# A change to a kernel

A Trainium2 kernel in raw Bass. Each change is traced through the code before it is run; then its result is given, and at the end why.

## The inputs

From the reference program:

~~~python
kernel_name = 'mk_adaln_d4_jaxref_r8_5e1dcc'
~~~

The reference program's inputs, by name, type and shape:

~~~text
L0_attn_hidden_states: float32 [4, 512, 256]
L0_attn_conv_w: float32 [8192, 1, 4]
L0_attn_w_qkv: float32 [256, 8192]
L0_attn_w_z: float32 [256, 4096]
L0_attn_w_b: float32 [256, 32]
L0_attn_w_a: float32 [256, 32]
L0_attn_w_out: float32 [4096, 256]
L0_attn_dt_bias: float32 [32]
L0_attn_A_log: float32 [32]
L0_attn_norm_w: float32 [128]
L0_ffn_gate_w: float32 [16, 256]
L0_ffn_w1: bfloat16 [16, 176, 256]
L0_ffn_w2: bfloat16 [16, 256, 176]
L0_ffn_w3: bfloat16 [16, 176, 256]
L0_ffn_sw1: bfloat16 [352, 256]
L0_ffn_sw2: bfloat16 [256, 352]
L0_ffn_sw3: bfloat16 [352, 256]
L0_c: float32 [4, 256]
L0_wmod: float32 [256, 1536]
L1_attn_wq: float32 [256, 3072]
L1_attn_wkv_a: float32 [256, 128]
L1_attn_kv_norm_w: float32 [64]
L1_attn_wkv_b: float32 [64, 4096]
L1_attn_wo: float32 [2048, 256]
L1_ffn_wq_gate: int32 [704, 256]
L1_ffn_s_gate: float32 [704]
L1_ffn_wq_up: int32 [704, 256]
L1_ffn_s_up: float32 [704]
L1_ffn_wq_down: int32 [256, 704]
L1_ffn_s_down: float32 [256]
L1_c: float32 [4, 256]
L1_wmod: float32 [256, 1536]
L2_attn_Wq_w: float32 [256, 256]
L2_attn_Wq_b: float32 [256]
L2_attn_Wo_w: float32 [256, 256]
L2_attn_Wo_b: float32 [256]
L2_attn_rms_w: float32 [256]
L2_ffn_select_weight: float32 [8, 256, 8]
L2_ffn_select_mean_diff: float32 [8, 256]
L2_ffn_imp_center: float32 [8]
L2_ffn_imp_slope: float32 [8]
L2_ffn_lora_update: float32 [8, 256, 8]
L2_ffn_lora_degen: float32 [8, 256, 8]
L2_ffn_bias_w: float32 [8, 256]
L2_ffn_debias_w: float32 [8, 256]
L2_c: float32 [4, 256]
L2_wmod: float32 [256, 1536]
L3_attn_Wq: float32 [256, 256]
L3_attn_Wk: float32 [256, 256]
L3_attn_Wv: float32 [256, 256]
L3_attn_Wo: float32 [256, 256]
L3_ffn_W1: float32 [1024, 256]
L3_ffn_W2: float32 [256, 1024]
L3_ffn_W3: float32 [1024, 256]
L3_c: float32 [4, 256]
L3_wmod: float32 [256, 1536]
~~~

## The kernel

This version passes the check below. Parts that the changes do not touch are left out, as marked.

~~~python
from contextlib import ExitStack
import numpy as np
import concourse.bass as bass
from concourse import mybir
ALU = mybir.AluOpType
ACT = mybir.ActivationFunctionType
AX_X = mybir.AxisListType.X
F32 = mybir.dt.float32
BF16 = mybir.dt.bfloat16
# ... lines 10 to 15 stand in the diff
NEG = -1.0e30
KH, RPH, DH = 16, 2, 128
GROUPS = 2 + RPH
TAPS = 4
EXPERTS, EHID, SHID = 16, 176, 352
# ... lines 21 to 29 left out
def after(eng, sem, count):
    if count > 0:
        eng.wait_ge(sem, count)
# ... lines 33 to 36 left out
class Phase:
# ... lines 38 to 42 left out
    def sb(self, name, shape, dt=F32):
        return self.ctx.enter_context(self.nc.sbuf_tensor(f"{self.name}_{name}", shape, dt))
    def sem(self, name):
        s = self.ctx.enter_context(self.nc.semaphore(f"{self.name}_{name}"))
        self.sems.append(s)
        return s
# ... lines 49 to 56 left out
    def __exit__(self, *e):
        return self.ctx.__exit__(*e)
class Core:
    def __init__(self, nc, ctx, dram):
        self.nc, self.dram = nc, dram
# ... lines 62 to 68 stand in the diff
        self.gt = sb("mask_gt", [P, P])
        self.neglt = sb("mask_neglt", [P, P])
        self.causal = sb("mask_causal", [P, P])
        self.blockneg = sb("mask_block", [P, P])
        self.hmask = sb("head_mask", [P, P // DK2])
# ... lines 74 to 76 left out
        self.ones = sb("ones", [P, P])
        self.nhalf = sb("nhalf", [P, 2 * NB * NC])
        self.phalf = sb("phalf", [P, NB * NC])
        self.bank = [ctx.enter_context(nc.psum_tensor(f"bank{i}", [P, 512], F32)) for i in range(8)]
def setup(k):
    nc, d = k.nc, k.dram
    with Phase(nc, "setup") as ph:
        loaded = ph.sem("loaded")
        consts = ph.sem("consts")
        with nc.Block() as block:
            @block.sync
            def _(sp):
                sp.dma_start(k.x[:, :, :, :], d["x"].rearrange("b (t p) d -> p b t d", p=P)).then_inc(loaded, 16)
                for i, m in enumerate((k.ident, k.le, k.gt, k.neglt, k.causal, k.blockneg)):
                    sp.dma_start(m[:, :], d["masks"][i]).then_inc(loaded, 16)
                sp.dma_start(k.hmask[:, :], d["head_mask"]).then_inc(loaded, 16)
                sp.wait_ge(loaded, 16 * 8)
            @block.vector
            def _(dve):
                dve.memset(k.ones[:, :], 1.0).then_inc(consts, 1)
                dve.memset(k.nhalf[:, :], -0.5).then_inc(consts, 1)
                dve.memset(k.phalf[:, :], 0.5).then_inc(consts, 1)
                dve.wait_ge(loaded, 16 * 8)
# ... lines 100 to 172 stand in the diff
    NT = NB * NC
    with Phase(nc, f"ln{layer}{half}") as ph:
        st = ph.sb("stats", [P, NT, 6])
        mv = ph.sb("mv", [P, NT, 2])
        ve = ph.sb("var_eps", [P, NT])
# ... lines 178 to 189 stand in the diff
                    dve.bn_stats(st[:, t, :], k.x[:, t // NC, t % NC, :]).then_inc(stats, 1)
                for t in range(NT):
                    dve.wait_ge(stats, t + 1)
                    dve.bn_aggr(mv[:, t, :], st[:, t, :]).then_inc(aggr, 1)
                dve.wait_ge(aggr, NT)
                dve.tensor_scalar(ve[:, :], mv[:, :, 1], 1.0e-5, None, ALU.add).then_inc(vare, 1)
                dve.wait_ge(rs, 1)
                for t in range(NT):
                    after(dve, turned, t - 3)
                    dve.tensor_scalar(xn[:, t % 4, :], k.x[:, t // NC, t % NC, :], mv[:, t, 0:1], rstd[:, t:t + 1],
                                      ALU.subtract, ALU.mult).then_inc(normed, 1)
            @block.gpsimd
            def _(pool):
                pool.wait_ge(vare, 1)
                pool.tensor_tensor(rstd[:, :], ve[:, :], k.nhalf[:, 0:NT], ALU.pow).then_inc(rs, 1)
                if fill:
                    fill(pool)
            @block.tensor
            def _(pe):
                for t in range(NT):
                    b, c = t // NC, t % NC
                    if c == 0:
                        after(pe, kept, KD * (b - 1))
                    pe.wait_ge(normed, t + 1)
                    for f in range(KD):
                        last = pe.transpose(k.bank[2 * f + b % 2][:, c * P:(c + 1) * P], xn[:, t % 4, f * P:(f + 1) * P],
                                            k.ident[:, :])
                    last.then_inc(turned, 1)
            @block.scalar
            def _(act):
                for b in range(NB):
# ... lines 221 to 228 stand in the diff
        g = k.gate[:, half, b, :] if isinstance(b, int) else k.gate[:, half, bass.ds(b, 1), :].rearrange("p o d -> p (o d)")
        dve.tensor_tensor(tmp[:, i, :, :], banks[i][:, :].rearrange("p (t d) -> p t d", t=2), mask_bc(g, 2),
                          ALU.mult).then_inc(tmp_s, 1)
    for i in range(2):
        xs = k.x[:, b, 2 * i:2 * i + 2, :] if isinstance(b, int) else \
# ... lines 234 to 236 left out
def finish(k):
    nc = k.nc
    with Phase(nc, "finish") as ph:
        stored = ph.sem("stored")
        with nc.Block() as block:
            @block.sync
            def _(sp):
                sp.dma_start(k.dram["out"].rearrange("b (t p) d -> p b t d", p=P), k.x[:, :, :, :]).then_inc(stored, 16)
                sp.wait_ge(stored, 16)
def delta_gates(k, gates, rates):
    nc, d = k.nc, k.dram
    H = KH * RPH
    with Phase(nc, "gates") as ph:
# ... lines 250 to 259 left out
        loaded, proj, taken, rate_s = ph.sem("loaded"), ph.sem("proj"), ph.sem("taken"), ph.sem("rate")
        step, expd, sums, exps = ph.sem("step"), ph.sem("expd"), ph.sem("sums"), ph.sem("exps")
        sig, ex_s, turned, row_s, stored = (ph.sem(n) for n in ("sig", "ex", "turned", "row", "stored"))
        flat = lambda t: t[:, :, :, :].rearrange("p h c b -> p (h c b)")
        with nc.Block() as block:
            @block.sync
            def _(sp):
                sp.dma_start(w[:, :, :], d["L0_wba"].rearrange("(k p) n -> p k n", p=P)).then_inc(loaded, 16)
                sp.dma_start(rows[:, 0, :], d["L0_attn_dt_bias"].partition_broadcast(P)).then_inc(loaded, 16)
                sp.dma_start(rows[:, 1, :], d["L0_attn_A_log"].partition_broadcast(P)).then_inc(loaded, 16)
                sp.wait_ge(row_s, 2)
                out = rates.rearrange("k j c (b t) -> (k j c b) t", b=NB)
                sp.dma_start(out[0:4 * P].rearrange("(m p) t -> p m t", p=P), exT[:, :, :]).then_inc(stored, 16)
                sp.dma_start(out[4 * P:], exT[0:RPH * NC * NB, 0, :]).then_inc(stored, 16)
                sp.wait_ge(stored, 32)
            @block.tensor
            def _(pe):
# ... lines 277 to 285 left out
                g = gates[:, :, 0, :, :].rearrange("p h c b -> p h (c b)")
                for i, m in enumerate((k.le, k.gt, k.ones)):
# ... lines 288 to 292 left out
                last.then_inc(turned, 1)
            @block.scalar
            def _(act):
# ... lines 296 to 300 left out
                act.activation(ex[:, :, :, :].rearrange("p h c b -> p h (c b)"),
                               gates[:, :, 0, :, :].rearrange("p h c b -> p h (c b)"), ACT.Exp).then_inc(ex_s, 1)
                for i in range(3):
                    act.wait_ge(sums, i + 1)
                    act.activation(gates[:, :, 2 + i, :, :].rearrange("p h c b -> p h (c b)"),
                                   k.bank[4 + i][:, :].rearrange("p (h c) -> p h c", h=H), ACT.Exp).then_inc(exps, 1)
                act.wait_ge(taken, 2 * NB)
                act.activation(gates[:, :, 1, :, :], gates[:, :, 1, :, :], ACT.Sigmoid).then_inc(sig, 1)
            @block.vector
            def _(dve):
                for b in range(NB):
                    dve.wait_ge(proj, b + 1)
                    bank = k.bank[b][:, 0:NC * 2 * H].rearrange("p (c h) -> p h c", h=2 * H)
                    dve.tensor_copy(gates[:, :, 1, :, b], bank[:, 0:H, :]).then_inc(taken, 1)
# ... lines 315 to 340 left out
                link(dve.tensor_scalar(gates[:, :, 0, :, :].rearrange("p h c b -> p h (c b)"),
# ... lines 342 to 344 left out
                dve.wait_ge(turned, 1)
# ... lines 346 to 348 left out
def delta_heads(k):
    with Phase(k.nc, "delta") as ph:
        gates = ph.sb("gates", [P, (KH + 1) * RPH, 5, NC, NB])
        rates = k.nc.dram_tensor("delta_rates", (KH + 1, RPH, NC, NB * P), F32).ap()
        delta_gates(k, gates[:, 0:KH * RPH, :, :, :], rates)
        with Phase(k.nc, "dh") as p2:
            delta_pipeline(k, p2, gates, rates)
# ... lines 356 to 366 left out
def delta_pipeline(k, ph, gates, rates):
    nc, d = k.nc, k.dram
    sb, sem = ph.sb, ph.sem
# ... lines 370 to 406 left out
    bank = k.bank
# ... lines 408 to 420 left out
    def turned(q, n):
        return 2 * NC * max(q, 0) + n
    def raw(q, n):
# ... lines 424 to 457 left out
        for kk in range(KD):
            last = pe.matmul(pj_bank(n), w[:, kk, :], k.hT[:, kk, n % NB, :], start=(kk == 0), stop=(kk == KD - 1))
        last.then_inc(s["t_pj"], 1)
    def project_z(pe, q, m):
        if m == 0:
            pe.wait_ge(s["v_cv"], count(q, V_ITEMS))
        elif m == 4:
            pe.wait_ge(s["a_sq"], turned(q, NC))
# ... lines 466 to 473 left out
    def turn_kq(pe, q, n):
# ... lines 475 to 480 left out
        after(pe, s["a_sq"], turned(q, n) if n % NC or q < 0 else 0)
# ... lines 482 to 661 left out
    def tap(act, q, n):
# ... lines 663 to 670 left out
        act.activation(raw(q, n), pj_bank(n), ACT.Copy, scale=taps(n)[:, TAPS - 1:TAPS]).then_inc(s["a_pj"], 1)
    def silu(act, q, n):
        N = count(q, n)
        act.wait_ge(s["v_cv"], N + 1)
        act.activation(raw(q, n), raw(q, n), ACT.Silu).then_inc(s["a_si"], 1)
    def silu_z(act, q, m):
# ... lines 677 to 679 left out
        act.activation(out, bank[PJ_B][:, :], ACT.Silu).then_inc(s["a_z"], 1)
    def squares(act, q, n):
        par, N = (q + 1) % 2, turned(q, n)
        act.wait_ge(s["t_kq"], N + 1)
        if n < NC - 1:
            act.activation(kt[:, par, n, :, :], b4(PJ_B), ACT.Copy)
# ... lines 686 to 689 left out
    def v_scaled(act, t, j):
# ... lines 691 to 696 left out
        for b in range(NB):
            last = act.activation(vs[j][:, b, :], bank[B_AUX][:, b * P:(b + 1) * P], ACT.Copy,
                                  scale=vsc[:, par, c, b:b + 1])
        last.then_inc(h["a_vs"], 1)
    def power(act, t, i, j):
# ... lines 702 to 706 left out
        for o in range(2):
            for half in halves:
                last = act.activation(out[half, :, o, half], src[halves[o], :, half], ACT.Copy)
        last.then_inc(h["a_pb"], 1)
    def power_c(act, t, i, j):
        h = hs[j]
        act.wait_ge(h["t_ct"], 6 * t + i)
        act.activation(cw[j][:, 0, :, :], square(j)[:, :, 0, :], ACT.Copy).then_inc(h["a_c"], 1)
    def z_copy(act, t, j):
# ... lines 716 to 719 left out
        act.activation(zz[j][:, :, :], b4(B_REC[j]), ACT.Copy).then_inc(h["a_zs"], 1)
    def w_copy(act, t, j):
        act.wait_ge(hs[j]["t_w"], t + 1)
        after(act, s["t_wo"], t)
        act.activation(ww[j][:, :, :], b4(B_REC[j]), ACT.Copy).then_inc(hs[j]["a_w"], 1)
# ... lines 725 to 731 left out
    def y_copy(act, t, j):
        q, a = t // NC, t % NC
        act.wait_ge(hs[j]["t_yt"], t + 1)
        if a > 1:
            act.wait_ge(s["v_ss"], turned(q, NC if a == 2 else 2 * NC))
        act.activation(ww[j][:, :, :], b4(B_REC[j]), ACT.Copy).then_inc(hs[j]["a_yt"], 1)
    def scalar_stage(act, t):
        q, a = t // NC, t % NC
        for i in range(6):
# ... lines 741 to 758 left out
            if i == 1:
# ... lines 760 to 764 left out
                if a == 2: silu(act, q, 12)
# ... lines 766 to 768 left out
                if a == 0: silu(act, q, 0)
# ... lines 770 to 776 left out
            if i == 2:
                if a == 0: silu(act, q, 1)
                power_c(act, t, 3, 0)
                if a == 0:
                    tap(act, q, 4)
                    silu(act, q, 2)
# ... lines 783 to 843 left out
    def key_vectors(dve, q):
        par, n = (q + 1) % 2, max(q, 0)
        dve.wait_ge(s["v_ss"], turned(q, NC))
# ... lines 847 to 857 left out
    def query_vectors(dve, q):
        par, n = (q + 1) % 2, max(q, 0)
        dve.wait_ge(s["v_ss"], turned(q, 2 * NC))
# ... lines 861 to 890 left out
        for half in halves:
# ... lines 892 to 905 left out
        for half in halves:
# ... lines 907 to 955 left out
    def normed(dve, t, j):
# ... lines 957 to 1129 left out
        def _(pe):
            pe.wait_ge(s["kq_in"], 32)
            for n in range(V_ITEMS, ITEMS):
                project(pe, -1, n)
            for n in range(2 * NC):
                turn_kq(pe, -1, n)
            kk_prod(pe, -1)
            qk_prod(pe, -1)
        @block.scalar
        def _(act):
            act.wait_ge(s["kq_in"], 32)
            for n in range(V_ITEMS, ITEMS):
                tap(act, -1, n)
                silu(act, -1, n)
            act.wait_ge(s["init_s"], len(zeroed))
            for n in range(2 * NC):
                squares(act, -1, n)
# ... lines 1147 to 1160 left out
        def _(pool):
            for v in zeroed:
                pool.memset(v[tuple([slice(None)] * len(v.shape))], 0.0).then_inc(s["init_s"], 1)
            pool.memset(kq[:, 1, :, :, S - P:], 0.0)
            pool.memset(gates[:, KH * RPH:, :, :, :], 0.0)
            pool.wait_ge(s["init_s"], len(zeroed))
            next_gates(pool, -1, 0)
            for j in HEADS: injected(pool, -1, j)
            value_scale(pool, -1)
            query_scale(pool, -1)
# ... lines 1171 to 1204 left out
            def _(pe):
                for t in range(STAGES):
                    tensor_stage(pe, t)
            @block.scalar
            def _(act):
                for t in range(STAGES):
                    scalar_stage(act, t)
            @block.vector
            def _(dve):
                for t in range(STAGES):
                    vector_stage(dve, t)
            @block.gpsimd
            def _(pool):
                for t in range(STAGES):
                    pool_stage(pool, t, kh)
# ... lines 1220 to 1222 left out
        def _(pe):
            for j in HEADS: v_turn(pe, 0, j)
            for f in (ks, z_prod, w_prod, x_prod, qs, pu, y_turn):
                for j in HEADS: f(pe, 0, j)
            for j in HEADS: w_out(pe, 0, j, more=False)
        @block.scalar
        def _(act):
            for f in (v_scaled, z_copy, w_copy, mean_sq, y_copy):
                for j in HEADS: f(act, 0, j)
        @block.vector
        def _(dve):
            for f in (rhs, zeta, q_state, output, normed):
                for j in HEADS: f(dve, 0, j)
            collect(dve, 0)
        @block.gpsimd
        def _(pool):
            rms(pool, 0)
# ... lines 1240 to 1245 left out
        sl = ph.sb("silu", [P, 2, S])
# ... lines 1247 to 1251 left out
        bank = k.bank
# ... lines 1253 to 1279 left out
                def _(act):
                    for n in range(pair):
                        m = n % tiles
                        act.wait_ge(up_s, n + 1)
                        after(act, hid_s if not weights else prod_s, n - 1)
                        sc = silu_scale[:, m:m + 1] if silu_scale is not None else 1.0
                        act.activation(sl[:, n % 2, :], bank[n % 2][:, :], ACT.Silu, scale=sc).then_inc(silu_s, 1)
# ... lines 1287 to 1312 left out
def experts(k):
# ... lines 1314 to 1316 left out
    with Phase(nc, "moe") as ph:
        w13 = ph.sb("w13", [P, KD, 2, NH0 * P], BF16)
        w2 = ph.sb("w2", [P, NH0, D])
        spread = ph.sb("spread", [P, NH0 * P], BF16)
        hs = ph.sb("h_split", [P, 3, KD, NB, S], BF16)
        shT = ph.sb("sharesT", [P, NB, S], BF16)
        with Phase(nc, "route") as p2:
# ... lines 1324 to 1334 left out
            loaded, gw_in, w2_in, w2_s, cst = (p2.sem(n) for n in ("loaded", "gw_in", "w2_in", "w2", "cst"))
            sco, sig, top, keys, mark = (p2.sem(n) for n in ("sco", "sig", "top", "keys", "mark"))
            st, shr, turned, kept = (p2.sem(n) for n in ("st", "shr", "turned", "kept"))
# ... lines 1338 to 1340 left out
            part = lambda j, i: hs[:, j, :, 2 * i:2 * i + 2, :].rearrange("p k b n -> p k (b n)")
            bankb = lambda i: k.bank[1 + i][:, :].bitcast(BF16)
            def loads(sp):
# ... lines 1344 to 1350 left out
                def _(sp):
                    sp.wait_ge(loaded, 32)
# ... lines 1353 to 1384 left out
                def _(pool):
                    pool.memset(key[:, :, :], -1.0).then_inc(zero, 1)
                    pool.memset(shs[:, :, :], 0.0).then_inc(zero, 1)
                    pool.wait_ge(zero, 2)
                    pool.memset(shs[:, :, 96:97], 1.0).then_inc(zero, 1)
# ... lines 1390 to 1439 left out
        for kk in range(KD):
# ... lines 1441 to 1444 left out
def quantised_mlp(k):
    nc, d = k.nc, k.dram
    with Phase(nc, "qmlp") as ph:
# ... lines 1448 to 1451 left out
        sd = ph.sb("s_down", [P, D])
        su = ph.sb("s_hidden", [P, 2, NH1])
        loaded, made = ph.sem("loaded"), ph.sem("made")
        def loads(sp):
# ... lines 1456 to 1462 left out
            def _(dve):
                dve.wait_ge(loaded, 64)
                dve.tensor_scalar(w[:, :, :, :].rearrange("p k g n -> p (k g n)"), wi[:, :, :, :].rearrange("p k g n -> p (k g n)"),
                                  -128.0, None, ALU.add).then_inc(made, 1)
                dve.tensor_scalar(dw[:, :, :], di[:, :, :], -128.0, None, ALU.add).then_inc(made, 1)
                dve.wait_ge(made, 2)
                dve.tensor_tensor(dw[:, :, :], dw[:, :, :], mask_bc(sd[:, :], NH1), ALU.mult).then_inc(made, 1)
        ph.clear()
        gated_mlp(k, "qmlp_run", NH1, float_up(k, w), dw, silu_scale=su[:, 0, :], up_scale=su[:, 1, :])
def hadamard_mlp(k):
    nc, d = k.nc, k.dram
    with Phase(nc, "hmlp") as ph:
        w = ph.sb("w", [P, KD, 2, HID3])
        dw = ph.sb("dw", [P, NH3, D])
        with Phase(nc, "fwht") as p2:
            va = p2.sb("va", [P, KD, HID3])
            vb = p2.sb("vb", [P, KD, HID3])
            w2_in, up_in, stage, turned, kept = (p2.sem(n) for n in ("w2_in", "up_in", "stage", "turned", "kept"))
            steps = HID3.bit_length() - 1
            def loads(sp):
# ... lines 1483 to 1485 left out
            with nc.Block() as block:
                @block.sync
                def _(sp):
                    sp.wait_ge(up_in, 16)
                @block.vector
                def _(dve):
                    dve.wait_ge(w2_in, 16)
                    for i in range(steps):
                        h = 1 << i
                        src, dst = (va, vb) if i % 2 == 0 else (vb, va)
                        s4 = src[:, :, :].rearrange("p k (n a h) -> p (k n) a h", a=2, h=h)
                        d4 = dst[:, :, :].rearrange("p k (n a h) -> p (k n) a h", a=2, h=h)
                        after(dve, stage, 2 * i)
                        dve.tensor_tensor(d4[:, :, 0, :], s4[:, :, 0, :], s4[:, :, 1, :], ALU.add).then_inc(stage, 1)
                        dve.tensor_tensor(d4[:, :, 1, :], s4[:, :, 0, :], s4[:, :, 1, :], ALU.subtract).then_inc(stage, 1)
                @block.tensor
                def _(pe):
                    pe.wait_ge(stage, 2 * steps)
                    src = va if steps % 2 == 0 else vb
                    for m in range(NH3):
                        for kk in range(KD):
                            last = pe.transpose(k.bank[m // 2][:, (m % 2) * D + kk * P:(m % 2) * D + (kk + 1) * P],
                                                src[:, kk, m * P:(m + 1) * P], k.ident[:, :])
                        if m % 2:
                            last.then_inc(turned, 1)
                @block.scalar
                def _(act):
                    for i in range(NH3 // 2):
                        act.wait_ge(turned, i + 1)
                        act.activation(dw[:, 2 * i:2 * i + 2, :].rearrange("p m n -> p (m n)"), k.bank[i][:, :], ACT.Copy,
                                       scale=HID3 ** -0.5).then_inc(kept, 1)
            p2.clear()
        gated_mlp(k, "hmlp_run", NH3, float_up(k, w), dw)
def attend(k, tag, heads, group, qT, kT, values, oT, blocks=None):
    nc = k.nc
    with Phase(nc, tag) as ph:
# ... lines 1522 to 1531 left out
        turned, kept, summed, out = (ph.sem(n) for n in ("turned", "kept", "summed", "out"))
# ... lines 1533 to 1536 left out
        bank = k.bank
# ... lines 1538 to 1543 left out
        with nc.Block() as block:
# ... lines 1545 to 1586 left out
            def _(dve):
# ... lines 1588 to 1618 left out
                def scale(h, t):
# ... lines 1620 to 1642 left out
                def _(pool):
                    for h, t in tiles:
                        n = NC * h + t
                        pool.wait_ge(share, n + 1)
                        ev = inner(row(h, t))
                        pool.tensor_tensor(ev, ev, row_bc(bc[:, 1, n % 2, 0:keys(t) // BLOCK], BLOCK), ALU.mult)\
                            .then_inc(scaled, 1)
# ... lines 1650 to 1678 left out
def project_out(k, tag, b, groups, oT, wo, bias=None):
# ... lines 1680 to 1686 left out
            def _(pe):
                for t in range(NC):
                    for g in range(groups):
                        last = pe.matmul(k.bank[t // 2][:, (t % 2) * D:(t % 2 + 1) * D], oT[:, g, t * P:(t + 1) * P],
                                         wo[:, g, :], start=(g == 0), stop=(g == groups - 1))
                    if t % 2:
                        last.then_inc(done, 1)
            @block.vector
            def _(dve):
                dve.wait_ge(done, 2)
                src = [k.bank[0], k.bank[1]]
                if bias is not None:
                    for i in range(2):
                        v = y[:, 2 * i:2 * i + 2, :]
                        dve.tensor_tensor(v, bias[:, 2 * i:2 * i + 2, :],
                                          k.bank[i][:, :].rearrange("p (t d) -> p t d", t=2), ALU.add).then_inc(bias_s, 1)
                    dve.wait_ge(bias_s, 2)
                    src = [y[:, 2 * i:2 * i + 2, :].rearrange("p t d -> p (t d)") for i in range(2)]
                add_gated(dve, k, 0, b, src, tmp, tmp_s, out_s, 0)
        ph.clear()
def latent_attention(k):
    nc, d = k.nc, k.dram
    HG = 2
    with Phase(nc, "mla") as ph:
# ... lines 1711 to 1717 left out
        with Phase(nc, "absorb") as p2:
# ... lines 1719 to 1722 left out
            loaded, q_s, v_s, kept = (p2.sem(n) for n in ("loaded", "q", "v", "kept"))
            def loads(sp):
# ... lines 1725 to 1762 left out
        raw = ph.sb("raw", [P, NC, P])
# ... lines 1764 to 1774 left out
            def _(dve):
                dve.memset(vp[:, :, :, :], 0.0).then_inc(zero, 1)
        ph.clear()
        SC = float(np.float32((DN + DR) ** -0.5))
        with nc.Fori(0, NB) as b:
            with Phase(nc, "mla_prep") as p2:
                names = "ht kv raw sq sse rs nrm nw rot rots lat kt ktt vps qa qx qn qs qc qd".split()
                s = {n: p2.sem(n) for n in names}
                with nc.Block() as block:
# ... lines 1784 to 1810 left out
                    def _(act):
# ... lines 1812 to 1824 left out
                        for i in range(2):
                            act.activation(vp[:, i, :, i * RANK:(i + 1) * RANK], kv[:, :, 0:RANK], ACT.Copy).then_inc(s["vps"], 1)
                    @block.gpsimd
                    def _(pool):
                        pool.wait_ge(s["sse"], 1)
                        pool.tensor_tensor(ss[:, 2, :], ss[:, 1, :], k.nhalf[:, 0:NC], ALU.pow).then_inc(s["rs"], 1)
                        pool.wait_ge(s["raw"], 1)
# ... lines 1832 to 1881 left out
def rotary_prep(k, w, keys, vtok):
    nc, d = k.nc, k.dram
    G = P // DK2
    with Phase(nc, "rot_prep") as ph:
# ... lines 1886 to 1897 left out
        biased, gated, added, spread = (ph.sem(n) for n in ("biased", "gated", "added", "spread"))
        bank = k.bank
        with nc.Block() as block:
            @block.sync
            def _(sp):
                for b in range(NB):
                    sp.wait_ge(rotated, b + 1)
                    for i in range(HPG):
                        for odd in range(2):
                            dst = keys[32 * i:32 * i + DK2, b * HPG:(b + 1) * HPG, :].rearrange("p (g o) n -> p o g n", o=2)
                            head = HPG * odd + i
                            sp.dma_start(dst[:, odd, :, :], kr[head * DK2:(head + 1) * DK2, b, :, :]).then_inc(spread, 16)
                sp.wait_ge(spread, 16 * 2 * HPG * NB)
# ... lines 1911 to 1945 left out
            def _(act):
                for s in range(NB + 1):
                    if s < NB:
                        for i in range(2):
# ... lines 1950 to 1952 left out
                            act.activation(htok[:, s % 2, 2 * i:2 * i + 2, :].rearrange("p t d -> p (t d)"), bank[i][:, :],
                                           ACT.Copy).then_inc(tok, 1)
# ... lines 1955 to 1959 left out
                    if s > 0:
# ... lines 1961 to 1966 left out
                        for i in range(2 * KD):
# ... lines 1968 to 1970 left out
                            act.activation((q if i < KD else qsw)[:, b % 2, i % KD, :], bank[4 + i][:, :], ACT.Identity,
                                           bias=w["bq"][:, i:i + 1]).then_inc(qe, 1)
                        for i in range(2):
                            act.wait_ge(vt, 2 * b + i + 1)
                            act.activation(vtok[:, b, 2 * i:2 * i + 2, :].rearrange("p t d -> p (t d)"), bank[2 + i][:, :],
                                           ACT.Copy).then_inc(vts, 1)
# ... lines 1977 to 2012 left out
def rotary_attend(k, w, keys, vtok, values):
    nc = k.nc
    with Phase(nc, "rot_att") as ph:
# ... lines 2016 to 2021 left out
        scored, maxed, turned, shifted = (ph.sem(n) for n in ("scored", "maxed", "turned", "shifted"))
        scoredT, expd, masked, weighed = (ph.sem(n) for n in ("scoredT", "expd", "masked", "weighed"))
        normed, projected, gated, added = (ph.sem(n) for n in ("normed", "projected", "gated", "added"))
        logs, inverted, ready, zero = (ph.sem(n) for n in ("logs", "inverted", "ready", "zero"))
        bank = k.bank
# ... lines 2027 to 2048 left out
        with nc.Block() as block:
            @block.tensor
            def _(pe):
# ... lines 2052 to 2067 left out
                def turn_max(G):
# ... lines 2069 to 2072 left out
                    last.then_inc(turned, 1)
# ... lines 2074 to 2104 left out
                def project(b):
                    pe.wait_ge(normed, 2 * HPG * (b + 1))
# ... lines 2107 to 2130 left out
            def _(dve):
# ... lines 2132 to 2141 left out
                def shift(G):
                    dve.wait_ge(turned, G + 1)
# ... lines 2144 to 2146 left out
                def normalise(G):
# ... lines 2148 to 2150 left out
                    for i in range(2):
                        at = g % 2 * HALF + 32 * i
                        dve.tensor_tensor(oT[at:at + 32, b % 2, g // 2, :], bank[7][i * HALF:i * HALF + 32, :],
                                          rec[i * HALF + 32:(i + 1) * HALF, G % 2, :], ALU.mult).then_inc(normed, 1)
                def add_out(b):
                    for i in range(2):
# ... lines 2157 to 2159 left out
                        dve.tensor_tensor(tmp[:, i, :, :], ring(("out", b, i))[:, :].rearrange("p (t d) -> p t d", t=2),
                                          mask_bc(k.gate[:, 0, b, :], 2), ALU.mult).then_inc(gated, 1)
# ... lines 2162 to 2175 left out
            def _(act):
                def exponent(G, n):
# ... lines 2178 to 2181 left out
                    act.activation(e[:, G % 2 * HPG + i, at:at + width], ring(("exp", G, st, i))[:, 0:width], ACT.Exp,
                                   scale=DK2 ** -0.5).then_inc(expd, 1)
                def invert(G):
                    act.wait_ge(weighed, G + 1)
                    after(act, normed, 2 * (G - 1))
# ... lines 2187 to 2189 left out
                    for i in range(2):
                        own_rec = rec[i * HALF + 32:(i + 1) * HALF, G % 2, :]
                        act.wait_ge(logs, 2 * G + i + 1)
                        act.activation(own_rec, own_rec, ACT.Exp, scale=-1.0).then_inc(inverted, 1)
# ... lines 2194 to 2203 left out
            def _(pool):
# ... lines 2205 to 2214 left out
                for G in range(NG):
                    if G % HPG == 2 and 2 <= G // HPG + 1 < NB:
                        space(G // HPG + 1)
                    for i in range(HPG):
                        pool.wait_ge(expd, nth(G, 1, i))
                        ev = e[:, G % 2 * HPG + i, 0:1024].rearrange("p (a n) -> p a n", a=2)[:, :, 0:P]
                        pool.affine_select(ev, ev, [[0, 2], [1, P]], ALU.is_ge, 0.0, channel_multiplier=-1).then_inc(masked, 1)
                    for i in range(HPG):
                        pool.wait_ge(expd, nth(G, 2, i))
                        ev = e[:, G % 2 * HPG + i, 896:1152].rearrange("p (a n) -> p a n", a=2)
                        pool.affine_select(ev, ev, [[0, 2], [1, P]], ALU.is_ge, 0.0, channel_multiplier=-1).then_inc(masked, 1)
        ph.clear()
def rotary_attention(k):
    nc, d = k.nc, k.dram
    with Phase(nc, "rot") as ph:
# ... lines 2230 to 2234 left out
        loaded, filled = ph.sem("loaded"), ph.sem("filled")
        def loads(sp):
# ... lines 2237 to 2240 left out
        def fill(pool):
# ... lines 2242 to 2244 left out
            for i in range(2):
                ones = values[:, :, :, :, :].rearrange("p r t (h a) n -> p (r t h) a n", a=2)\
                    [:, :, i, 32 + i * DK2:32 + (i + 1) * DK2]
                pool.memset(ones, 1.0).then_inc(filled, 1)
        layernorm(k, 2, 0, loads, fill)
        with nc.Block() as block:
            @block.sync
            def _(sp):
                sp.wait_ge(loaded, 112)
# ... lines 2254 to 2256 left out
def block_prepare(k, w, keys, queries, values):
    nc = k.nc
    with Phase(nc, "blk_prep") as ph:
        projected, evicted, vproj, vkept = (ph.sem(n) for n in ("projected", "evicted", "vproj", "vkept"))
        bank = k.bank
        with nc.Block() as block:
# ... lines 2263 to 2282 left out
            def _(dve):
                for b in range(NB):
                    for n in range(2 * HPG):
                        dve.wait_ge(projected, 2 * HPG * b + n + 1)
                        if n < HPG:
                            dve.tensor_tensor(keys[:, b * HPG + n, :], bank[n][:, :], w["own"][:, :], ALU.add)\
                                .then_inc(evicted, 1)
                        else:
                            dve.scalar_tensor_tensor(queries[:, b * HPG + n - HPG, :], bank[n][:, :], DK2 ** -0.5,
                                                     w["seen"][:, :], ALU.mult, ALU.add).then_inc(evicted, 1)
            @block.scalar
            def _(act):
                for b in range(NB):
                    for i in range(2):
                        act.wait_ge(vproj, 2 * b + i + 1)
                        act.activation(values[:, b, 2 * i:2 * i + 2, :, :].rearrange("p t h n -> p (t h n)"), bank[i][:, :],
                                       ACT.Copy).then_inc(vkept, 1)
        ph.clear()
def block_attend(k, w, keys, queries, values):
# ... lines 2302 to 2304 left out
    with Phase(nc, "blk_att") as ph:
# ... lines 2306 to 2311 left out
        scored, maxed, turned, shifted = (ph.sem(n) for n in ("scored", "maxed", "turned", "shifted"))
# ... lines 2313 to 2316 left out
        bank = k.bank
# ... lines 2318 to 2332 left out
        for n, u in enumerate(users):
# ... lines 2334 to 2350 left out
        with nc.Block() as block:
            @block.tensor
            def _(pe):
# ... lines 2354 to 2369 left out
                def turn_max(G):
# ... lines 2371 to 2374 left out
                    last.then_inc(turned, 1)
# ... lines 2376 to 2443 left out
            def _(dve):
                def maximum(G, st):
                    for i in range(HPG):
                        dve.wait_ge(scored, nth(G, HPG * st + i))
                        after(dve, turned, G - 1)
# ... lines 2449 to 2455 left out
                def shift(G):
                    dve.wait_ge(turned, G + 1)
# ... lines 2458 to 2468 left out
                def add_out(b):
                    for i in range(2):
# ... lines 2471 to 2473 left out
                        dve.tensor_tensor(tmp[:, i, :, :], ring(("out", b, i))[:, :].rearrange("p (t d) -> p t d", t=2),
                                          mask_bc(k.gate[:, 0, b, :], 2), ALU.mult).then_inc(gated, 1)
# ... lines 2476 to 2489 left out
            def _(act):
# ... lines 2491 to 2498 left out
                def take(G):
                    act.wait_ge(summed, G + 1)
                    after(act, shared, G - HPG + 1)
                    act.activation(sums[:, G % HPG, :], bank[7][:, :], ACT.Copy).then_inc(taken, 1)
                def log_sums(b):
                    act.wait_ge(taken, HPG * (b + 1))
                    act.activation(sums[:, :, :], sums[:, :, :], ACT.Ln, bias=w["lift"][:, 0:1]).then_inc(logs, 1)
# ... lines 2506 to 2514 left out
            def _(pool):
                def clear_corners(t, done, upto, G, at, n):
                    for i in range(HPG):
                        pool.wait_ge(upto, nth(G, HPG * n + i))
                        ev = t[:, i, at:at + (1024 if n == 1 else 2 * P)].rearrange("p (a n) -> p a n", a=2)[:, :, 0:P]
                        pool.affine_select(ev, ev, [[0, 2], [1, P]], ALU.is_ge, 0.0, channel_multiplier=-1).then_inc(done, 1)
# ... lines 2521 to 2526 left out
def block_attention(k):
    nc, d = k.nc, k.dram
    with Phase(nc, "blk") as ph:
# ... lines 2530 to 2533 left out
        loaded = ph.sem("loaded")
        with Phase(nc, "blk_in") as p2:
            for n, s in (("wkq", [P, KD, 2 * HPG, P]), ("wv", [P, KD, D]), ("own", [P, S]), ("seen", [P, S])):
                w[n] = p2.sb(n, s)
            def loads(sp):
# ... lines 2539 to 2542 left out
            layernorm(k, 3, 0, loads)
            with nc.Block() as block:
                @block.sync
                def _(sp):
                    sp.wait_ge(loaded, 128)
# ... lines 2548 to 2550 left out
def low_rank_update(k):
    nc, d = k.nc, k.dram
    N, R = LN_N, LN_N * LN_S
    with Phase(nc, "lora") as ph:
# ... lines 2555 to 2568 left out
        gt = ph.sb("gate", [P, NC, N])
# ... lines 2570 to 2576 left out
        loaded, made = ph.sem("loaded"), ph.sem("made")
        def loads(sp):
# ... lines 2579 to 2584 left out
        layernorm(k, 2, 1, loads)
        with nc.Block() as block:
            @block.vector
            def _(dve):
                dve.memset(neg[:, :], -1.0).then_inc(made, 1)
                dve.memset(key[:, :, :], -1.0).then_inc(made, 1)
                dve.memset(bb[:, :, :], 0.0).then_inc(made, 1)
                dve.wait_ge(loaded, 96)
                for kk in range(KD):
                    dve.tensor_tensor(shared[:, kk, :].rearrange("p (n s) -> p n s", s=LN_S),
                                      wu[:, kk, :].rearrange("p (n s) -> p n s", s=LN_S), row_bc(md[:, kk, :], LN_S), ALU.mult).then_inc(made, 1)
        ph.clear()
        names = "ht tk tok pr df nn ssq sco st sig top keys mark pick bt btc out tmp fin".split()
        with nc.Fori(0, NB) as b:
            with Phase(nc, "lora_run") as p2:
                s = {n: p2.sem(n) for n in names}
                pr_bank = k.bank[2][:, :].rearrange("p (t n) -> p t n", t=NC)
                with nc.Block() as block:
# ... lines 2603 to 2627 left out
                    def _(act):
                        for i in range(2):
                            act.wait_ge(s["tk"], i + 1)
                            act.activation(htok[:, 2 * i:2 * i + 2, :].rearrange("p t d -> p (t d)"), k.bank[i][:, :], ACT.Copy)\
# ... lines 2632 to 2643 left out
                        act.activation(bT[:, :, :].rearrange("p t n -> p (t n)"), k.bank[3][:, :], ACT.Copy).then_inc(s["btc"], 1)
# ... lines 2645 to 2688 left out
                        dve.tensor_tensor(y[:, :, :], y[:, :, :], htok[:, :, :], ALU.add).then_inc(s["fin"], 1)
                        dve.wait_ge(s["fin"], 4)
                        add_gated(dve, k, 1, b, [y[:, 2 * i:2 * i + 2, :].rearrange("p t d -> p (t d)") for i in range(2)],
                                  tmp, s["tmp"], s["fin"], 0)
                p2.clear()
# ... lines 2694 to 2710 stand in the diff
def program(nc, dram, upto=None):
    with ExitStack() as ctx:
        k = Core(nc, ctx, dram)
        for name, stage in stages():
            stage(k)
# ... lines 2716 to 2718 left out
def constants(bf16):
# ... lines 2720 to 2741 left out
    scale = f32((DN + DR) ** -0.5)
    c["rope1_q"] = scale * np.stack([np.tile(np.concatenate([-sin, sin], 1).T, (2, 1)), np.tile(cos.T, (4, 1))], 1)
# ... lines 2744 to 2750 left out
    spread = np.zeros((P, NH0 * P), np.float32)
    for part in range(3):
        spread[32 * part:32 * part + EXPERTS] = e == np.arange(EXPERTS)[:, None]
    spread[96:97] = e == EXPERTS
    c["spread"] = spread.astype(bf16)
    return c
def layout(x):
# ... lines 2758 to 2764 left out
    for l in range(4):
        o[f"L{l}_cT"] = t(x[f"L{l}_c"].T)
        o[f"L{l}_wmod"] = x[f"L{l}_wmod"]
# ... lines 2768 to 2832 left out
def kernel(**inputs):
# ... lines 2834 to 2838 left out
    dram = {n[3:]: nc.dram_tensor(n, a.shape, mybir.dt.from_np(a.dtype), kind="ExternalInput").ap()
            for n, a in arrays.items()}
    dram["out"] = nc.dram_tensor("out", (NB, S, D), F32, kind="ExternalOutput").ap()
# ... lines 2842 to 2844 left out
~~~

## The check

Each version is built for the chip and then run in the instruction-level simulator with its race detector on. The run must end, and the outputs must be finite and agree with the reference within bounds. A version can fail by a data race, a semaphore race, a deadlock, NaN or inf, wrong values, a read of memory that it has not written, or a refusal by the build. The simulator fills memory that was never written with NaN and refuses most reads of bytes that still belong to an earlier tile.

## Change 1, to the kernel above

~~~diff
--- before.py
+++ after.py
@@ -10,6 +10,7 @@
 I32 = mybir.dt.int32
 P = 128
 NB, S, D = 4, 512, 256
+LAYERS = 4
 NC = S // P
 KD = D // P
 HALF = P // 2
@@ -62,7 +63,8 @@
         sb = lambda n, s, dt=F32: ctx.enter_context(nc.sbuf_tensor(n, s, dt))
         self.x = sb("x_res", [P, NB, NC, D])
         self.gate = sb("gate", [P, 2, NB, D])
-        self.mod = sb("mod", [P, 4, KD, NB])
+        self.mod = sb("mod", [P, LAYERS, 4, KD, NB])
+        self.later = nc.dram_tensor("later_gates", (LAYERS - 1, 2, P, NB, D), F32).ap()
         self.hT = sb("hT", [P, KD, NB, S])
         self.ident = sb("ident", [P, P])
         self.le = sb("mask_le", [P, P])
@@ -100,73 +102,100 @@
                 for half, full in ((k.ident_h, k.ident), (k.causal_h, k.causal), (k.blockneg_h, k.blockneg)):
                     dve.tensor_copy(half[:, :], full[:, :]).then_inc(consts, 1)
         ph.clear()
-def modulation(k, layer):
+def modulations(k, later):
     nc, d = k.nc, k.dram
-    with Phase(nc, f"mod{layer}") as ph:
-        cT = ph.sb("cT", [P, KD, NB])
-        w = ph.sb("w", [P, KD, 6 * D])
-        cbc = ph.sb("cbc", [P, KD, NB, P])
-        size = ph.sb("size", [P, 2, 2, 2 * D])
-        side = ph.sb("side", [P, 2, 2, 2 * D])
-        loaded, silu, spread = ph.sem("loaded"), ph.sem("silu"), ph.sem("spread")
-        mods, gates, kept = ph.sem("mods"), ph.sem("gates"), ph.sem("kept")
-        size_s, side_s = ph.sem("size"), ph.sem("side")
+    with Phase(nc, "mod") as ph:
+        cT = ph.sb("cT", [P, LAYERS, KD, NB])
+        w = ph.sb("w", [P, 2, KD, 6 * D])
+        cbc = ph.sb("cbc", [P, LAYERS, KD, NB, P])
+        raw = ph.sb("raw", [P, 4, 2 * D])
+        side = ph.sb("side", [P, 4, 2 * D])
+        gate = ph.sb("gate", [P, 2, 2, NB, D])
+        c_in, w_in, silu, spread = ph.sem("c_in"), ph.sem("w_in"), ph.sem("silu"), ph.sem("spread")
+        mods, mods_kept = ph.sem("mods"), ph.sem("mods_kept")
+        gates, raw_s, side_s = ph.sem("gates"), ph.sem("raw"), ph.sem("side")
+        size_s, gates_kept, stored = ph.sem("size"), ph.sem("gates_kept"), ph.sem("stored")
         parts = (0, 1, 3, 4)
+        mod_bank = lambda l: k.bank[5 + l % 2]
+        gate_of = lambda l: k.gate if l == 0 else gate[:, l % 2]
         with nc.Block() as block:
             @block.sync
             def _(sp):
-                sp.dma_start(cT[:, :, :], d[f"L{layer}_cT"].rearrange("(k p) b -> p k b", p=P)).then_inc(loaded, 16)
-                sp.dma_start(w[:, :, :], d[f"L{layer}_wmod"].rearrange("(k p) n -> p k n", p=P)).then_inc(loaded, 16)
+                for l in range(LAYERS):
+                    sp.dma_start(cT[:, l, :, :], d[f"L{l}_cT"].rearrange("(k p) b -> p k b", p=P)).then_inc(c_in, 16)
+                for l in range(LAYERS):
+                    if l > 1:
+                        sp.wait_ge(gates, 4 * (l - 1))
+                    sp.dma_start(w[:, l % 2, :, :], d[f"L{l}_wmod"].rearrange("(k p) n -> p k n", p=P)).then_inc(w_in, 16)
+                for l in range(1, LAYERS):
+                    sp.wait_ge(gates_kept, 4 * (l + 1))
+                    sp.dma_start(later[l - 1].rearrange("g p b d -> p g b d"), gate_of(l)).then_inc(stored, 16)
+                sp.wait_ge(stored, 16 * (LAYERS - 1))
             @block.scalar
             def _(act):
-                act.wait_ge(loaded, 32)
-                act.activation(cT[:, :, :], cT[:, :, :], ACT.Silu).then_inc(silu, 1)
+                act.wait_ge(c_in, 16 * LAYERS)
+                act.activation(cT[:, :, :, :], cT[:, :, :, :], ACT.Silu).then_inc(silu, 1)
                 act.wait_ge(silu, 1)
-                for kk in range(KD):
-                    for b in range(NB):
-                        last = act.activation(cbc[:, kk, b, :], k.ones[:, :], ACT.Copy, scale=cT[:, kk, b:b + 1])
-                last.then_inc(spread, 1)
+                def broadcast(l):
+                    for kk in range(KD):
+                        for b in range(NB):
+                            last = act.activation(cbc[:, l, kk, b, :], k.ones[:, :], ACT.Copy,
+                                                  scale=cT[:, l, kk, b:b + 1])
+                    last.then_inc(spread, 1)
+                broadcast(0)
+                for l in range(LAYERS):
+                    if l + 1 < LAYERS:
+                        broadcast(l + 1)
+                    for n in range(4):
+                        act.wait_ge(gates, 4 * l + n + 1)
+                        after(act, gates_kept, 4 * (l - 1) + n + 1)
+                        act.activation(raw[:, n, :], k.bank[1 + n][:, :], ACT.Copy, scale=4.0).then_inc(raw_s, 1)
             @block.tensor
             def _(pe):
-                pe.wait_ge(loaded, 32)
-                pe.wait_ge(silu, 1)
-                for i, part in enumerate(parts):
-                    for f in range(KD):
-                        for kk in range(KD):
-                            last = pe.matmul(k.bank[0][:, (i * KD + f) * NB:(i * KD + f + 1) * NB],
-                                             w[:, kk, part * D + f * P:part * D + (f + 1) * P], cT[:, kk, :],
-                                             start=(kk == 0), stop=(kk == KD - 1))
-                last.then_inc(mods, 1)
-                pe.wait_ge(spread, 1)
-                for g, part in enumerate((2, 5)):
-                    for b in range(NB):
-                        for kk in range(KD):
-                            last = pe.matmul(k.bank[1 + 2 * g + b // 2][:, (b % 2) * D:(b % 2 + 1) * D],
-                                             cbc[:, kk, b, :], w[:, kk, part * D:(part + 1) * D],
-                                             start=(kk == 0), stop=(kk == KD - 1))
-                        if b % 2:
-                            last.then_inc(gates, 1)
+                for l in range(LAYERS):
+                    pe.wait_ge(w_in, 16 * (l + 1))
+                    pe.wait_ge(silu, 1)
+                    after(pe, mods_kept, 4 * (l - 1))
+                    for i, part in enumerate(parts):
+                        for f in range(KD):
+                            for kk in range(KD):
+                                last = pe.matmul(mod_bank(l)[:, (i * KD + f) * NB:(i * KD + f + 1) * NB],
+                                                 w[:, l % 2, kk, part * D + f * P:part * D + (f + 1) * P], cT[:, l, kk, :],
+                                                 start=(kk == 0), stop=(kk == KD - 1))
+                    last.then_inc(mods, 1)
+                    pe.wait_ge(spread, l + 1)
+                    for g, part in enumerate((2, 5)):
+                        for b in range(NB):
+                            n = 2 * g + b // 2
+                            if b % 2 == 0:
+                                after(pe, raw_s, 4 * (l - 1) + n + 1)
+                            for kk in range(KD):
+                                last = pe.matmul(k.bank[1 + n][:, (b % 2) * D:(b % 2 + 1) * D],
+                                                 cbc[:, l, kk, b, :], w[:, l % 2, kk, part * D:(part + 1) * D],
+                                                 start=(kk == 0), stop=(kk == KD - 1))
+                            if b % 2:
+                                last.then_inc(gates, 1)
             @block.vector
             def _(dve):
-                dve.wait_ge(mods, 1)
-                n = KD * NB
-                for i in range(4):
-                    dve.tensor_scalar(k.mod[:, i, :, :].rearrange("p k b -> p (k b)"), k.bank[0][:, i * n:(i + 1) * n],
-                                      float(i % 2), None, ALU.add).then_inc(kept, 1)
-                for n in range(4):
-                    dve.wait_ge(gates, n + 1)
-                    bank = k.bank[1 + n][:, :]
-                    sz, sd = size[:, n // 2, n % 2, :], side[:, n // 2, n % 2, :]
-                    dve.tensor_scalar(sz, bank, -1.0, None, ALU.mult).then_inc(size_s, 1)
-                    dve.wait_ge(size_s, 3 * n + 1)
-                    dve.tensor_tensor(sz, sz, bank, ALU.max).then_inc(size_s, 1)
-                    dve.tensor_scalar(sd, bank, 0.0, -0.5, ALU.is_ge, ALU.add).then_inc(side_s, 1)
-                    dve.wait_ge(size_s, 3 * n + 2)
-                    dve.tensor_scalar(sz, sz, 0.25, 2.0, ALU.max, ALU.mult).then_inc(size_s, 1)
-                    dve.wait_ge(side_s, n + 1)
-                    dve.wait_ge(size_s, 3 * n + 3)
-                    out = k.gate[:, n // 2, 2 * (n % 2):2 * (n % 2) + 2, :].rearrange("p b d -> p (b d)")
-                    dve.tensor_tensor(out, sd, sz, ALU.mult).then_inc(kept, 1)
+                for l in range(LAYERS):
+                    dve.wait_ge(mods, l + 1)
+                    n = KD * NB
+                    for i in range(4):
+                        dve.tensor_scalar(k.mod[:, l, i, :, :].rearrange("p k b -> p (k b)"),
+                                          mod_bank(l)[:, i * n:(i + 1) * n], float(i % 2), None, ALU.add)\
+                            .then_inc(mods_kept, 1)
+                    if l > 2:
+                        dve.wait_ge(stored, 16 * (l - 2))
+                    for n in range(4):
+                        dve.wait_ge(raw_s, 4 * l + n + 1)
+                        after(dve, gates_kept, 4 * (l - 1) + n + 1)
+                        dve.tensor_scalar(side[:, n, :], raw[:, n, :], 0.0, -0.5, ALU.is_ge, ALU.add).then_inc(side_s, 1)
+                        dve.wait_ge(side_s, 4 * l + n + 1)
+                        dve.tensor_tensor(raw[:, n, :], raw[:, n, :], side[:, n, :], ALU.mult).then_inc(size_s, 1)
+                        dve.wait_ge(size_s, 4 * l + n + 1)
+                        out = gate_of(l)[:, n // 2, 2 * (n % 2):2 * (n % 2) + 2, :].rearrange("p b d -> p (b d)")
+                        dve.scalar_tensor_tensor(out, raw[:, n, :], 0.5, side[:, n, :], ALU.max, ALU.mult)\
+                            .then_inc(gates_kept, 1)
         ph.clear()
 def layernorm(k, layer, half, loads=None, fill=None):
     nc = k.nc
@@ -178,12 +207,17 @@
         rstd = ph.sb("rstd", [P, NT])
         xn = ph.sb("xn", [P, 4, D])
         stats, aggr, vare, rs = ph.sem("stats"), ph.sem("aggr"), ph.sem("vare"), ph.sem("rs")
-        normed, turned, kept = ph.sem("normed"), ph.sem("turned"), ph.sem("kept")
+        normed, turned, kept, gate_in = ph.sem("normed"), ph.sem("turned"), ph.sem("kept"), ph.sem("gate_in")
         with nc.Block() as block:
-            if loads:
-                @block.sync
-                def _(sp):
+            fetch = (layer, 1) if half == 0 else (layer + 1, 0)
+            @block.sync
+            def _(sp):
+                if 0 < fetch[0] < LAYERS:
+                    sp.dma_start(k.gate[:, fetch[1], :, :], k.later[fetch[0] - 1, fetch[1]]).then_inc(gate_in, 16)
+                if loads:
                     loads(sp)
+                if 0 < fetch[0] < LAYERS:
+                    sp.wait_ge(gate_in, 16)
             @block.vector
             def _(dve):
                 for t in range(NT):
@@ -221,8 +255,8 @@
                     act.wait_ge(turned, NC * (b + 1))
                     for f in range(KD):
                         act.activation(k.hT[:, f, b, :], k.bank[2 * f + b % 2][:, :], ACT.Identity,
-                                       bias=k.mod[:, 2 * half, f, b:b + 1],
-                                       scale=k.mod[:, 2 * half + 1, f, b:b + 1]).then_inc(kept, 1)
+                                       bias=k.mod[:, layer, 2 * half, f, b:b + 1],
+                                       scale=k.mod[:, layer, 2 * half + 1, f, b:b + 1]).then_inc(kept, 1)
         ph.clear()
 def add_gated(dve, k, half, b, banks, tmp, tmp_s, out_s, n0):
     for i in range(2):
@@ -2694,17 +2728,14 @@
 def stages():
     return [
         ("setup", lambda k: setup(k)),
-        ("mod0", lambda k: modulation(k, 0)),
+        ("mods", lambda k: modulations(k, k.later)),
         ("ln00", lambda k: layernorm(k, 0, 0)),
         ("a0", lambda k: delta_heads(k)),
         ("f0", lambda k: experts(k)),
-        ("mod1", lambda k: modulation(k, 1)),
         ("a1", lambda k: latent_attention(k)),
         ("f1", lambda k: quantised_mlp(k)),
-        ("mod2", lambda k: modulation(k, 2)),
         ("a2", lambda k: rotary_attention(k)),
         ("f2", lambda k: low_rank_update(k)),
-        ("mod3", lambda k: modulation(k, 3)),
         ("a3", lambda k: block_attention(k)),
         ("f3", lambda k: hadamard_mlp(k)),
     ]
~~~

### Trace

1. Hunks in order.
   - Constants: `LAYERS = 4`.
   - Core: `mod` becomes `[P, LAYERS, 4, KD, NB]`. DRAM `later` is `(3, 2, P, NB, D)`.
   - `modulation` becomes `modulations`. It has SBUF `cT`, `w` (2 slots), `cbc`, `raw`, `side` and `gate` (2 slots), banks 1-4 for gates and 5/6 for mods, and semaphores `c_in`, `w_in`, `silu`, `spread`, `mods`, `mods_kept`, `gates`, `raw`, `side`, `size`, `gates_kept` and `stored`.
   - `layernorm`: new `gate_in`, a fetch of half of `k.gate` on sync, and `k.mod` indexed by layer.
   - `stages`: `mods` once, with mod1..mod3 removed.

2. Persistent space. `mod` grows from 4·2·4·4 = 128 B to 512 B per partition, so growth is 384 B. In the mod phase, `w` is 2·2·1536·4 = 24576 B, `cbc` is 4·2·4·128·4 = 16384 B, `raw` and `side` are 8192 B each, `gate` is 2·2·4·256·4 = 16384 B, and `cT` is 128 B. That is about 72 KiB. The visible residents `x`, `gate` and `hT` add 40 KiB, and the masks are small, so there is ample room.

3. `c_in`: four DMAs, and ACT waits `16 * LAYERS` = 64, the full total of all increments. No subset of four DMAs reaches 64, so every `cT` slice has landed. PE reads `cT` only after `silu` ≥ 1, which follows the in-place Silu. This closes.

4. `w_in`: can PE's wait be met by the wrong DMA? Sync runs:
   `for l in range(LAYERS): if l > 1: sp.wait_ge(gates, 4 * (l - 1))`, then the DMA to `w[:, l % 2]` with `.then_inc(w_in, 16)`.
   - l=0 issues without a wait, and l=1 issues without a wait. Both are in flight, to slots 0 and 1, on one semaphore.
   - PE at l=0 runs `pe.wait_ge(w_in, 16 * (l + 1))`, which is 16.
   - Each DMA's 16 arrives as separate increments from up to 16 engines. DMA 0 may have given 10 and DMA 1 six, making 16 with part of slot 0 not landed.
   - The Trainium skill (DMA: Bandwidth & Descriptors) states exactly this: with two DMAs in flight on one semaphore, a wait for the earlier one's count can pass early through the later one's completions, and order on one queue is not completion order.
   
   Does another wait on PE close it? The next is `pe.wait_ge(silu, 1)`. It depends on `c_in` reaching 64, which concerns the `cT` loads only. `mods_kept` is skipped at l=0 (count -4). Nothing orders DMA 1's issue after DMA 0's landing. The wait for 16 can be met by different sets of increments, and the first matmul reads `w[:, 0, ...]`.

5. The same question for later trips.
   - l=1: PE waits 32. DMA 2 is issued only once `gates` ≥ 4, and PE may then wait for 32 while DMA 1 and DMA 2 are both open. DMA 2's increments can also count, so the fault repeats.
   - l=2 waits 48, with DMA 3 issued after `gates` ≥ 8, which needs layer 1 computed. DMA 2 can still be in flight then.
   - l=3 waits 64, the full total, and is sound.

6. Reuse of `w` slots. The DMA for l=2 into slot 0 waits `gates` ≥ 4. The fourth increment is on the last layer-0 gate matmul, and matmuls complete in program order, so all slot 0 reads are done. l=3 waits 8, likewise for slot 1. No overwrite of data that PE still reads here.

7. `stored`: DVE at l=3 runs `dve.wait_ge(stored, 16 * (l - 2))` = 16 before overwriting `gate` slot 1, used by l=1. Sync issues store 1 after `gates_kept` ≥ 8 and store 2 after `gates_kept` ≥ 12. DVE finishes layer 2 (count 12) before it reaches this wait, so store 2 may be in flight while store 1 is not complete. Again 16 can be a mixture. This is a second partial wait on a shared DMA semaphore, met later.

8. Gate pipeline over PSUM. PE writes bank 1+n at layer l after `raw_s` ≥ 4(l-1)+n+1: at l=1, n=0 that is 1, the ACT copy of bank 1. ACT waits `gates` ≥ 4l+n+1. DVE no longer reads banks 1-4. Mods use banks 5 and 6 alternately: l=2 waits `mods_kept` ≥ 4, l=3 waits 8. At l=1 the other bank is fresh. No bank conflict.

9. `raw` and `side` reuse. ACT's overwrite waits `gates_kept` ≥ 4(l-1)+n+1; at l=1, n=0 this is 1, after the reader. At l=0 counts are ≤ 0 and skipped. DVE waits `raw_s`, `side_s` and `size_s` at 4l+n+1, each raised by its own producer in order. These chains are sound.

10. Arithmetic. `raw` = 4g and `side` = ±0.5. `raw*side` = 2|g|, max 0.5, times side gives sign·max(|g|, 0.25). The old form was 2·max(|g|, 0.25)·(±0.5), the same. Operands are all fp32 in SBUF starting at partition 0. `scalar_tensor_tensor` is in the form used in `block_prepare`.

11. Broadcasts. `cbc[:, l]` is a distinct slot per layer. `spread` is raised by ACT once each, and PE waits l+1. ACT's strict FIFO makes the last increment cover its predecessors. There is no cycle: `broadcast(l + 1)` needs only `silu`, and DVE's l=3 wait needs store 1, which sync reaches after `gates` ≥ 8 and the w load.

12. `later` and `layernorm`. Stores for l=1..3 are all waited with `stored` ≥ 48 at the end. In ln(1,0) the fetch is (1,1), index `later[0, 1]`; ln(0,1) fetches (1,0); ln(3,1) gives 4 and is skipped; ln(0,0) gives layer 0, skipped. `gate_in` counts one DMA and waits 16. The target half is the one not used by the upcoming sub-block, whose last reader was in an earlier block. Layernorm calls inside experts, MLA and the MLP helpers are left out. `k.mod[:, layer, ...]` is all written by DVE in the mod phase.

13. Weighing. Values, space, banks and deadlock close. The shared `w_in` semaphore with partial waits is reached first, at layer 0; `stored` repeats it later. Several DMA increments can meet the same wait, so the forecast is that the race detector reports a semaphore race at PE's wait on `w_in`.

Verdict before the run: it fails with a semaphore race (chance of passing: 13 in 100).

### Result

The version failed with a semaphore race.

~~~text
SemaphoreRace: PE (I-199) waits for semaphore $103 mod_w_in >= 16, which can be met by SP (I-102) (incremented it to 16) and also by SP (I-103) (incremented it to 32): on hardware the wait may pass after either.
~~~

## Trying a fix

Steps 4 and 5 found this: I-199 is PE's layer-0 wait for `mod_w_in` >= 16, and I-102 and I-103 are the first two `w` loads. Step 7 names the same slip on `stored`. Both semaphores need one count per slot.

~~~diff
--- before.py
+++ after.py
@@ -112,8 +112,10 @@
         side = ph.sb("side", [P, 4, 2 * D])
         gate = ph.sb("gate", [P, 2, 2, NB, D])
-        c_in, w_in, silu, spread = ph.sem("c_in"), ph.sem("w_in"), ph.sem("silu"), ph.sem("spread")
+        c_in, silu, spread = ph.sem("c_in"), ph.sem("silu"), ph.sem("spread")
+        w_in = [ph.sem(f"w_in{i}") for i in range(2)]
         mods, mods_kept = ph.sem("mods"), ph.sem("mods_kept")
         gates, raw_s, side_s = ph.sem("gates"), ph.sem("raw"), ph.sem("side")
-        size_s, gates_kept, stored = ph.sem("size"), ph.sem("gates_kept"), ph.sem("stored")
+        size_s, gates_kept = ph.sem("size"), ph.sem("gates_kept")
+        stored = [ph.sem(f"stored{i}") for i in range(2)]
         parts = (0, 1, 3, 4)
         mod_bank = lambda l: k.bank[5 + l % 2]
@@ -127,9 +129,11 @@
                     if l > 1:
                         sp.wait_ge(gates, 4 * (l - 1))
-                    sp.dma_start(w[:, l % 2, :, :], d[f"L{l}_wmod"].rearrange("(k p) n -> p k n", p=P)).then_inc(w_in, 16)
+                    sp.dma_start(w[:, l % 2, :, :], d[f"L{l}_wmod"].rearrange("(k p) n -> p k n", p=P))\
+                        .then_inc(w_in[l % 2], 16)
                 for l in range(1, LAYERS):
                     sp.wait_ge(gates_kept, 4 * (l + 1))
-                    sp.dma_start(later[l - 1].rearrange("g p b d -> p g b d"), gate_of(l)).then_inc(stored, 16)
-                sp.wait_ge(stored, 16 * (LAYERS - 1))
+                    sp.dma_start(later[l - 1].rearrange("g p b d -> p g b d"), gate_of(l)).then_inc(stored[l % 2], 16)
+                for l in (LAYERS - 2, LAYERS - 1):
+                    sp.wait_ge(stored[l % 2], 16 * ((l + 1) // 2))
             @block.scalar
             def _(act):
@@ -154,5 +158,5 @@
             def _(pe):
                 for l in range(LAYERS):
-                    pe.wait_ge(w_in, 16 * (l + 1))
+                    pe.wait_ge(w_in[l % 2], 16 * (l // 2 + 1))
                     pe.wait_ge(silu, 1)
                     after(pe, mods_kept, 4 * (l - 1))
@@ -186,5 +190,5 @@
                             .then_inc(mods_kept, 1)
                     if l > 2:
-                        dve.wait_ge(stored, 16 * (l - 2))
+                        dve.wait_ge(stored[l % 2], 16 * ((l - 1) // 2))
                     for n in range(4):
                         dve.wait_ge(raw_s, 4 * l + n + 1)
~~~

Each `w_in` slot receives its second load only after `gates` shows that PE passed the first wait. Store 3 follows `gates_kept` >= 16, hence DVE's wait for store 1, and the end waits are 32 for slot 1 and 16 for slot 0. The phase gains two semaphores, 14 in all, which is small against the 256 on the core, of which some are reserved. The remaining risk is a fault that the first one hid, such as one in a left-out layernorm caller. Chance of passing: 85 in 100.

The patched version passed the check.

The pass confirms the patch as a whole in the simulator; it was not run on a chip. It cures the fault and gives up no overlap: loads and stores issue behind the same waits as before. The `stored` edits had no run of their own, so the run does not show that they were needed. "Both semaphores need one count per slot" is too strong: waiting on each DMA before issuing the next would also do.

## Why change 1 failed

By the message and the Trainium skill's DMA page, a wait below what two unordered DMAs can add to one semaphore does not show which of them landed. On a chip, matmuls may then read parts of `w[:, 0]` that have not landed, so this is real harm (not run). In the old `modulation`, both loads shared `loaded`, but PE and ACT each waited for 32, the full total.

The trace in hindsight. The forecast was right. Step 4 decided it and holds. Steps 5 and 7 named further partial waits, `w_in` at 32 and 48 and `stored` at 16. The message reports none of these, and they were not run separately. By the code they are sound findings.

The patched version has neither. In it, the l=3 store on `stored[1]` needs `gates_kept` at 16, which comes after DVE's wait for 16. Its pass settles for the checker the doubts over gate values, banks and the `later` fetches. Step 12 left the `layernorm` calls in omitted lines open.

To carry over. When single loads become a double-buffered loop, check each DMA semaphore wait below the full total of what may be in flight. The next DMA on that semaphore must be ordered after that wait, or after the increments that the wait counts. A semaphore for each slot makes this easier, since only the DMAs of one slot then have to be ordered in this way.
